# A change to a kernel

A Trainium2 kernel in Tile for eight cores. Each change is traced through the code before it is run; then its result is given, and at the end why.

## The inputs

From the reference program:

~~~python
kernel_name = 'mk_early_fusion_d1_tok_img768_r4_0e612b'
~~~

The reference program's inputs, by name, type and shape, before any split over the cores:

~~~text
x: bfloat16 [32, 3, 224, 224]
txt: bfloat16 [32, 77, 192]
L0_tok_W: bfloat16 [192, 3, 16, 16]
L0_tok_b: bfloat16 [192]
L0_attn_dw_w: bfloat16 [192, 1, 9]
L0_attn_pw_w: bfloat16 [12, 16, 16]
L0_attn_pw_b: bfloat16 [192]
L0_attn_ak_w: bfloat16 [12, 9, 16]
L0_attn_ak_b: bfloat16 [108]
L0_attn_pt_w: bfloat16 [192, 192]
L0_attn_pt_b: bfloat16 [192]
L0_ffn_Wg: bfloat16 [192, 8]
L0_ffn_W1: bfloat16 [8, 192, 1024]
L0_ffn_W2: bfloat16 [8, 512, 192]
~~~

## The kernel

This version passes the check below. Parts that the changes do not touch are left out, as marked.

~~~python
import numpy as np
import ml_dtypes
import concourse.bass as bass
import concourse.tile as tile
from concourse import mybir
from concourse.libnrt import PhysicalAddress
from concourse.replica_groups import get_dma_mask_from_physical
from concourse.libnrt import logical_to_physical_core_id
BF = mybir.dt.bfloat16
F32 = mybir.dt.float32
U32 = mybir.dt.uint32
I32 = mybir.dt.int32
ALU = mybir.AluOpType
ACTF = mybir.ActivationFunctionType
AX = mybir.AxisListType
NB = 4
L = 333
D = 192
T = 111
NT = 3
H = 12
KK = 9
IPG = 16
E = 8
HF = 512
CAP = int(1.2 * 32 * L / E)
REG = 768
CH = 256
RW = 196
BIG = 1 << 20
W = 400
def input_shard_spec():
    c = ("core_a", "core_b", "hbm")
    return {"x": (c, None, None, None), "txt": (c, None, None)}
def _hilbert(p):
    n = 1 << p
    pts = np.zeros((n * n, 2), dtype=np.int32)
    for d in range(n * n):
# ... lines 39 to 51 left out
        pts[d] = (x, y)
    return pts
def _consts():
    c = {}
# ... lines 56 to 85 left out
    c["mk"] = mk
    val = np.zeros((128, 256), np.float32)
    val[0, 0:T] = 1
    val[0, 128:256] = 1
    c["val"] = val
    io = np.tile(np.arange(8, dtype=np.float32), (128, 1))
    z = np.zeros((128, 3 * 384), np.float32)
    z[0:98] = c["pm"]
    a = np.concatenate([si, mk, io], axis=1)
    b2 = np.concatenate([z, ut, val], axis=1)
    return (np.ascontiguousarray(a).astype(ml_dtypes.bfloat16),
            np.ascontiguousarray(b2).astype(ml_dtypes.bfloat16))
BIAS = [0.02 * i for i in range(40)]
class Plan:
    HOP = 0.15
    def __init__(self, slots):
        self.free = {}
        self.slots = {k: [0.0] * n for k, n in slots.items()}
        self.done = {}
        self.live = []
        self.table = "exp"
        self.banks = list(range(slots["mm"]))
        self.cur = None
        self.fill = None
    def take(self):
        k = self.banks.pop(0)
        self.cur["banks"].append(k)
        return k
    def start(self, it):
        op = it["next"]
        if op[0] == "wait":
            if any(k not in self.done for k in op[1]):
                return None
            return max([it["t"]] + [self.done[k] for k in op[1]])
        if op[0] == "acq":
            h = sorted(self.slots[op[1]])
            return None if len(h) < op[2] else max(it["t"], h[op[2] - 1])
        if op[0] == "lat":
            return it["t"]
        return max(it["t"] + self.HOP, self.free.get(op[0], 0.0))
    def step(self, it):
        t = self.start(it)
# ... lines 128 to 130 left out
        elif op[0] == "lat":
            t += op[1]
        elif op[0] != "wait":
            if op[0] == "PE" and self.fill:
                self.fill(t - self.free["PE"])
            t += op[1]
            if len(op) > 2 and op[2] != self.table:
                t += 1.3
                self.table = op[2]
# ... lines 140 to 142 left out
    def pull(self, it):
        self.cur = it
        while True:
            op = it["next"] = next(it["g"], None)
            if op is not None and op[0] == "rel":
                if op[1] == "mm":
                    self.banks += it["banks"]
                    it["banks"] = []
                self.slots[op[1]] += [it["t"]] * op[2]
            elif op is not None and op[0] == "done":
                self.done[op[1]] = it["t"] + (op[2] if len(op) > 2 else 0.0)
            else:
                return
    def add(self, *gens):
        for pr, g in gens:
            it = {"g": g, "t": 0.0, "pr": pr, "banks": []}
            self.pull(it)
            self.live.append(it)
    def run(self, until=lambda: False):
        while not until():
            self.live = [it for it in self.live if it["next"] is not None]
            if not self.live:
                return
            c = [(self.start(it), i) for i, it in enumerate(self.live)]
            i = min((t + self.live[i]["pr"], i) for t, i in c if t is not None)[1]
            self.step(self.live[i])
def kernel(tc: tile.TileContext, ins: dict, outs: list) -> None:
# ... lines 170 to 172 left out
    V, A, G, P, S = nc.vector, nc.scalar, nc.gpsimd, nc.tensor, nc.sync
# ... lines 174 to 186 left out
    er = np.tile(np.arange(8, dtype=np.float32) * REG, (128, 1))
# ... lines 188 to 192 left out
    xd = [nc.dram_tensor(f"xd{q}", [E * REG, RW], BF) for q in range(2)]
    yd = [nc.dram_tensor(f"yd{q}", [2 * L * 2, 192], BF) for q in range(2)]
    import contextlib
    with contextlib.ExitStack() as es:
# ... lines 197 to 200 left out
        fk = es.enter_context(tc.sbuf_pool(name="ffn", bufs=3))
        f6 = es.enter_context(tc.sbuf_pool(name="ffn6", bufs=6))
        f4 = es.enter_context(tc.sbuf_pool(name="ffn4", bufs=4))
# ... lines 204 to 207 left out
        def ct(name, shape, dt=BF):
            return cp.tile(shape, dt, name=name)
        big = ct("big", [128, 8 * NB * NT * 192])
        RV = big[:].rearrange("p (r f) -> p r f", r=8)
        X = [big[:, b * 3136:(b + 1) * 3136].rearrange("p (h w) -> p h w", h=14) for b in range(NB)]
        Wn = big[:, 12544:14080].rearrange("p (c f) -> p c f", c=2)
        Wp = big[:, 14080:15616].rearrange("p (c j o) -> p c j o", c=2, j=8)
        WT = big[0:96, 16128:18176].rearrange("p (j o) -> p j o", j=8)
# ... lines 216 to 219 left out
        ident = si[:, 8:136]
# ... lines 221 to 223 left out
        def load_x(b, sh, eng):
            for c in range(3):
                eng.dma_start(X[b][48 * sh + c * 16:48 * sh + c * 16 + 16, :, 0:224 - 8 * sh],
                              xin[b, c].rearrange("(ph py) w -> py ph w", py=16)[:, :, 8 * sh:224])
        def shift_x(b):
            flat = big[:, b * 3136:(b + 1) * 3136]
            S.dma_start(flat[48:96, 0:3128], flat[0:48, 8:3136])
# ... lines 231 to 263 left out
        akn = ct("akn", [108, 16])
        G.dma_start(akn[:], ins["L0_attn_ak_w"].rearrange("h k i -> (h k) i"))
        ptn = ct("ptn", [128, 2, 192])
        A.dma_start(ptn[:, 0, :], ins["L0_attn_pt_w"][0:128])
        A.dma_start(ptn[0:64, 1, :], ins["L0_attn_pt_w"][128:192])
        with nc.allow_non_contiguous_dma(reason="small"):
            G.dma_start(pwb[:, 0:1], pb[0:128])
# ... lines 271 to 273 left out
        akbr = ct("akbr", [1, 108])
        G.dma_start(akbr[:], ins["L0_attn_ak_b"].rearrange("(o a) -> o a", o=1))
        ptbr = ct("ptbr", [1, 192])
        G.dma_start(ptbr[:], ins["L0_attn_pt_b"].rearrange("(o a) -> o a", o=1))
        tkt = ct("tkt", [128, 2, NT, 2], I32)
        S.dma_start(tkt[:], dr_tk.rearrange("p (a t k) -> p a t k", a=2, t=NT))
# ... lines 280 to 282 left out
        rmask = ct("rmask", [1, 128], F32)
        S.dma_start(rmask[:], dr_mask[bass.ds(pid, 1), :])
        WG = ct("WG", [128, 2, 8])
        G.memset(WG[0:64, 1, :], 0.0)
        S.dma_start(WG[:, 0, :], ins["L0_ffn_Wg"][0:128])
        S.dma_start(WG[64:128, 1, :], ins["L0_ffn_Wg"][128:192])
        HB = [ct(f"HB{b}", [128, NT, 192]) for b in range(NB)]
        XT0 = [ct(f"XT0_{b}", [128, W]) for b in range(NB)]
        XT1 = [ct(f"XT1_{q}", [128, W]) for q in range(NB // 2)]
        XN = [ct(f"XN{b}", [128, 640]) for b in range(NB)]
        H2 = HB
        XK = [ct(f"XK{b}", [128, NT, 2, RW]) for b in range(NB)]
# ... lines 295 to 302 left out
            V.memset(XK[b][:, :, :, 194:196], 0.0)
            G.tensor_copy(XK[b][:, :, :, 192:194].bitcast(I32), tkt[:, b % 2].unsqueeze(3))
        OSB = ct("OSB", [128, NB, NT, 192])
        mh = ct("mh", [128, NT], F32)
        V.memset(mh[:], -0.5)
        TT = NB * NT
        OH = ct("OH", [128, TT, 16])
        WW = ct("WW", [128, TT, 2], F32)
        PS = ct("PS", [128, TT, 16], F32)
        DS = ct("DS", [128, TT, 2], U32)
        MM = [pmm.tile([128, 512], F32, name=f"mm{i}") for i in range(4)]
        turn = [0, 0]
        plan = Plan({"mm": 4, "tp": 2, "ff": 2, "img": 3, "exp": 6, "xg": 4, "act": 4, "xs": 8, "pr": 4})
        for m in MM:
            V.memset(m[:], 0.0)
        def warm(us):
            if us > 0.4 and plan.banks:
                for _ in range(int(0.6 * us / 0.067)):
                    P.matmul(MM[plan.banks[0]][:, 0:128], lhsT=zz[:], rhs=zz[:], start=True, stop=True)
        plan.fill = warm
        def bank():
            return MM[plan.take()][:]
        def bank2():
            return bank().rearrange("p (a f) -> p a f", a=2)
        SL = [ct(f"SL{i}", [128, 2, 256]) for i in range(3)]
        for t_ in SL:
            G.memset(t_[:], 0.0)
        CW = ct("CW", [128, 9, 2, 128])
        AK = ct("AK", [128, 3, 108])
        AKB = ct("AKB", [128, 108])
        PTW = ct("PTW", [128, 3, 192])
        PTB = ct("PTB", [128, 192])
# ... lines 335 to 342 left out
        CA = {}
# ... lines 344 to 347 left out
        ET = mybir.EngineType
        with tc.manual_schedule(engines={ET.PE, ET.DVE}):
            for s in range(2):
                V.tensor_copy(Wp[:, :, :, 48 * s:48 * s + 48],
                              Wn.rearrange("p c (r s j) -> p c s j r", s=2, j=8)[:, :, s])
            for _ in range(44):
                P.matmul(MM[0][:, 0:128], lhsT=zz[:], rhs=zz[:], start=True, stop=True)
            for c in range(2):
                for h in range(2):
                    tp = ptp.tile([128, 1024], BF, name="tp")
                    for i in range(4):
                        P.transpose(tp[0:96, i * 128:(i + 1) * 128], Wp[:, c, 4 * h + i, :], ident)
                    V.tensor_copy(WT[:, 4 * h:4 * h + 4, c * 128:(c + 1) * 128], tp[0:96, 0:512].rearrange("p (j o) -> p j o", j=4))
            V.tensor_copy(tokbf[:], tokb[:])
        W1 = ct("W1", [128, E, 1024])
        W1c = ct("W1c", [128, E, 512])
        W2 = ct("W2", [128, E, 4, 192])
        for e in range(E):
            S.dma_start(W1[:, e, :], ins["L0_ffn_W1"][e, 0:128, :])
            S.dma_start(W1c[0:64, e, :], ins["L0_ffn_W1"][e, 128:192, 512:1024])
            S.dma_start(W1c[64:128, e, :], ins["L0_ffn_W1"][e, 128:192, 0:512])
            S.dma_start(W2[:, e, :, :], ins["L0_ffn_W2"][e].rearrange("(j p) d -> p j d", p=128))
        xz = ct("xz", [128, 3, RW])
        G.memset(xz[:], 0.0)
        G.memset(xz[:, :, 192:194].bitcast(I32), BIG)
        for q in range(2):
            S.dma_start(xd[q][:, :].rearrange("(p i r) w -> p i (r w)", i=16, r=3),
                        xz[:].rearrange("p r w -> p (r w)").unsqueeze(1).to_broadcast([128, 16, 3 * RW]))
        def layernorm(src, out_, nm):
            yield "DVE", 1.23
            st = sk.tile([128, NT, 6], F32, name="st" + nm)
            mv = sk.tile([128, NT, 2], F32, name="mv" + nm)
            for t in range(NT):
# ... lines 381 to 383 left out
            rs = sk.tile([128, NT], F32, name="rs" + nm)
            rv = sk.tile([128, NT], F32, name="rv" + nm)
# ... lines 386 to 389 left out
            nb = sk.tile([128, NT], F32, name="nb" + nm)
            V.scalar_tensor_tensor(nb[:], mv[:, :, 0], -1.0, rs[:], ALU.mult, ALU.mult)
            yield "ACT", 1.3
            for t in range(NT):
                A.activation(out_(t), src[:, t, :], ACTF.Identity, bias=nb[:, t:t + 1], scale=rs[:, t:t + 1])
        def three():
            x0, x1 = bank2(), bank2()
            r = [x0[:, 0, 0:192], x0[:, 1, 0:192], x1[:, 0, 0:192]]
            return tuple(r) + (x0[:, :, 0:192],)
        def evac3(dst, src):
            A.copy(dst[:, 0:2], src[3])
            A.copy(dst[:, 2], src[2])
        def front(b):
            yT = wk.tile([128, 2, 196], BF, name="yT")
            yield "wait", [f"x{b}"]
            yield "acq", "ff", 1
            yield "PE", 1.75
            yps = pff.tile([128, 512], F32, name="ff")
            xv = X[b][0:96].rearrange("p h (w j) -> p j h w", j=16)
# ... lines 409 to 413 left out
            for c in range(2):
                A.activation(yT[:, c, :], yps[:, c * 196:(c + 1) * 196], ACTF.Identity, bias=tokbf[:, c:c + 1])
            yield "rel", "ff", 1
            yield "acq", "tp", 1
            yield "PE", 0.35
            tp = ptp.tile([128, 1024], BF, name="tp")
            tpv = tp[0:98, 0:384].rearrange("p (a d) -> p a d", a=2)
# ... lines 421 to 423 left out
            yb = wk.tile([98, 2, 192], BF, name="yb")
# ... lines 425 to 441 left out
            for src, dst, r0, r1 in ((0, XT0[b], 0, 128), (lo, XT1[b // 2], qq, qq + 64)):
                yield "acq", "tp", 1
                yield "PE", 0.2
                tp = ptp.tile([128, 1024], BF, name="tp")
# ... lines 446 to 452 left out
        def prep():
            yield "wait", ["small"]
            yield "DVE", 0.55
            V.tensor_tensor(bdT[:, 0, :].rearrange("p (h i) -> p h i", i=16),
# ... lines 457 to 463 left out
            tp = ptp.tile([128, 1024], BF, name="tp")
# ... lines 465 to 481 left out
        def prep2():
            yield "wait", ["small2"]
            yield "acq", "tp", 1
            yield "PE", 0.6
            tp = ptp.tile([128, 1024], BF, name="tp")
# ... lines 487 to 506 left out
            tp = ptp.tile([128, 1024], BF, name="tp")
# ... lines 508 to 521 left out
        def conv(q):
            ca = ca_[q] = {}
            yield "wait", [f"front{2 * q}", "prepc"]
            for key, xt in (((0, XT0[2 * q])), ((1, XT0[2 * q + 1])), ((2, XT1[q]))):
                if key == 1:
                    yield "wait", [f"front{2 * q + 1}"]
                yield "acq", "ff", 1
                yield "PE", 1.5
                cps = pff.tile([128, 512], F32, name="ff")
# ... lines 531 to 540 left out
        def attn(b):
            q, p = b // 2, b % 2
            yield "wait", [f"front{2 * q}", f"front{2 * q + 1}", "prep"]
            yield "acq", "img", 1
            yield "acq", "mm", 2
# ... lines 546 to 552 left out
            vs = wk.tile([128, NT, 192], BF, name="vs")
            yield "ACT", 0.6
            evac3(vs, vps)
            yield "rel", "mm", 2
            yield "wait", [f"conv{q}"]
            ca = ca_[q]
            yield "acq", "mm", 1
# ... lines 560 to 567 left out
            mx = sk.tile([128, NT, 12], F32, name="mx")
            yield "DVE", 0.94
            V.tensor_reduce(mx[:], kps[:, 0:324].rearrange("p (t k h) -> p t h k", k=9, h=12), AX.X, ALU.max)
            ks = wk.tile([128, NT, 9, 12], F32, name="ks")
            V.tensor_tensor(ks[:], kview, mx[:].unsqueeze(2).to_broadcast([128, NT, 9, 12]), ALU.subtract)
            ex = wk.tile([128, NT, 9, 12], BF, name="ex")
# ... lines 574 to 577 left out
            sm = sk.tile([128, NT, 12], F32, name="sm")
            V.tensor_reduce(sm[:], ex[:].rearrange("p t k h -> p t h k"), AX.X, ALU.add)
            rc = sk.tile([128, NT, 12], BF, name="rc")
            with nc.allow_low_precision(reason="softmax weights are bf16"):
                V.reciprocal(rc[:], sm[:])
            wt = wk.tile([128, NT, 9, 12], BF, name="wt")
# ... lines 584 to 592 left out
            ws = wk.tile([128, 9, NT, 12], BF, name="ws")
# ... lines 594 to 599 left out
            P.matmul(aps[3], lhsT=ident, rhs=HB[b][:, 0:2, :].rearrange("p t (h d) -> p t d h", d=16), start=True, stop=False)
            P.matmul(aps[2], lhsT=ident, rhs=HB[b][:, 2, :].rearrange("p (h d) -> p d h", d=16), start=True, stop=False)
            last = [max(x for x in range(9) if ((6 - x) % 3 == 2) == w) for w in (False, True)]
            for u in range(NT):
                yield "acq", "pr", 1
                yield "DVE", 0.97
                pr = pk.tile([128, 9, 16, 12], BF, name="pr")
                V.tensor_tensor(pr[:], vs[:, u, :].rearrange("p (d h) -> p d h", h=12).unsqueeze(1).to_broadcast([128, 9, 16, 12]),
                                ws[:, :, u, :].unsqueeze(2).to_broadcast([128, 9, 16, 12]), ALU.mult)
                yield "PE", 0.95
                for k in range(9):
                    t = (u - k + 4) % 3
                    s = (t + k - 4 - u) // 3
                    P.matmul(aps[t], lhsT=si[:, 8 + s:136 + s], rhs=pr[:, k, :, :], start=False, stop=(u == 2 and k == last[t == 2]))
                yield "rel", "pr", 1
            yield "ACT", 0.6
            A.copy(H2[b][:, 0:2].rearrange("p t (h d) -> p t d h", d=16), aps[3].rearrange("p t (d h) -> p t d h", h=12))
            A.copy(H2[b][:, 2].rearrange("p (h d) -> p d h", d=16), aps[2].rearrange("p (d h) -> p d h", h=12))
            yield "rel", "img", 1
            yield "rel", "mm", 2
            yield from layernorm(H2[b], lambda t: XK[b][:, t, 0, 0:192], "2")
            x2 = wk.tile([128, 2, NT, 128], BF, name="x2")
            for c in range(2):
                yield "acq", "tp", 1
                yield "PE", 0.2
                tp = ptp.tile([128, 1024], BF, name="tp")
                for t in range(NT):
                    P.transpose(tp[:, t * 128:t * 128 + 128], XK[b][:, t, 0, c * 64:c * 64 + 128], ident)
                yield "ACT", 0.38
                A.copy(x2[:, c, :, :], tp[:, 0:384].rearrange("p (t n) -> p t n", t=NT))
                yield "rel", "tp", 1
            yield "acq", "mm", 1
            yield "PE", 0.2
            lps = bank()
            for t in range(NT):
# ... lines 635 to 637 left out
            lg = sk.tile([128, NT, 8], F32, name="lg")
            V.tensor_copy(lg[:], lps[:, 0:24].rearrange("p (t e) -> p t e", t=NT))
            m8 = sk.tile([128, NT, 8], F32, name="m8")
            i8 = sk.tile([128, NT, 8], U32, name="i8")
            for t in range(NT):
                V.max(m8[:, t, :], lg[:, t, :])
            for t in range(NT):
                V.max_index(i8[:, t, :], m8[:, t, :], lg[:, t, :])
            ts = slice(b * NT, (b + 1) * NT)
            fi = sk.tile([128, NT, 2], F32, name="fi")
            V.tensor_tensor(WW[:, ts, 0], m8[:, :, 1], m8[:, :, 0], ALU.subtract)
            V.tensor_copy(fi[:], i8[:, :, 0:2])
            oh = OH[:, ts, :].rearrange("p t (k e) -> p t k e", k=2)
            V.tensor_tensor(oh, fi[:].unsqueeze(3).to_broadcast([128, NT, 2, 8]),
                            io8.unsqueeze(1).unsqueeze(1).to_broadcast([128, NT, 2, 8]), ALU.is_equal)
            yield "rel", "mm", 1
            yield "acq", "mm", 1
            yield "PE", 0.25
            pps = bank()
            def rep(tt, n):
                return OH[0:T, tt, :].unsqueeze(1).to_broadcast([T, n, 16])
            mms = [(ut[0:T, 0:128], rep(b * NT + u, NT), 0) for u in range(NT)]
            mms += [(ident[0:T], rep(b * NT + u, NT - 1 - u), u + 1) for u in range(NT - 1)]
            if p:
                mms += [(ut[0:T, 128:256], rep((b - 1) * NT + u, NT), 0) for u in range(NT)]
            for i, (l_, r_, t0) in enumerate(mms):
                P.matmul(pps[:, t0 * 16:48], lhsT=l_, rhs=r_, start=(i == 0), stop=(i == len(mms) - 1))
            yield "DVE", 1.25
            V.tensor_copy(PS[:, ts, :], pps[:, 0:48].rearrange("p (t f) -> p t f", t=NT))
            sp = sk.tile([128, NT, 8], F32, name="sp")
            V.tensor_tensor(sp[:], PS[:, ts, 0:8], PS[:, ts, 8:16], ALU.add)
            V.tensor_tensor(sp[:], sp[:], ert.unsqueeze(1).to_broadcast([128, NT, 8]), ALU.add)
            sq = sk.tile([128, NT, 2, 8], F32, name="sq")
            V.tensor_tensor(sq[:], oh, sp[:].unsqueeze(2).to_broadcast([128, NT, 2, 8]), ALU.mult)
            sd = sk.tile([128, NT, 2], F32, name="sd")
            V.tensor_reduce(sd[:], sq[:], AX.X, ALU.add)
            V.tensor_copy(DS[:, ts, :], sd[:])
            yield "rel", "mm", 1
            yield "done", f"route{b}"
            yield "DVE", 0.25
            V.tensor_copy(XK[b][:, :, 1, 0:192], XK[b][:, :, 0, 0:192])
            for t in range(NT):
                for k in range(2):
                    yield "POOL", 0.95
                    i_ = G.indirect_dma_start(
                        xd[q][:, :], bass.IndirectOffsetOnAxis(ap=DS[0:T, b * NT + t, k:k + 1], axis=0),
                        XK[b][0:T, t, k, :], None)
                    tc.declare_no_dep(i_.ins, group=f"xd{q}", reason="slots are distinct")
                    tc.add_to_no_dep_group(f"xd{q}", i_.ins)
            yield "done", f"disp{b}", 2.0
        XS = {}
        def loads(q):
            yield "wait", [f"disp{2 * q}", f"disp{2 * q + 1}"]
            for e in range(E):
                yield "acq", "xs", 1
                yield "SP", 0.6
                xs = XS[(q, e)] = xk.tile([128, 2, RW], BF, name="xs")
                S.dma_start(xs[:], xd[q][e * REG:e * REG + CH, :].rearrange("(p c) w -> p c w", c=2))
                yield "done", f"load{q}{e}", 2.3
        ET = mybir.EngineType
        def load_counts(engines, ap):
            return nc.values_load_multi_w_load_instructions(
                ap, engines=engines, min_val=0, max_val=2 * L, skip_runtime_bounds_check_because="counts of tokens")[1]
        CN = ct("CN", [128, 2, 8], F32)
        FL = ct("FL", [1, 2, 24], F32)
        FI = ct("FI", [1, 2, 24], F32)
        FM = ct("FM", [1, 2, 8], F32)
        FE = ct("FE", [1, 2, 8], F32)
        FN = ct("FN", [1, 4], F32)
        VT = ct("VT", [1, 2, 2, 8], I32)
        VN = ct("VN", [1, 4], I32)
        CM = ct("CM", [1, 2, 8], I32)
        def counts(q):
            yield "wait", [f"route{2 * q}", f"route{2 * q + 1}"]
            yield "acq", "mm", 1
            yield "PE", 0.4
            cps = bank()
            for k in range(2):
                for t in range(6):
                    P.matmul(cps[:, 0:8], lhsT=ut[0:T, 128:256], rhs=OH[0:T, 6 * q + t, 8 * k:8 * k + 8],
                             start=(k == 0 and t == 0), stop=(k == 1 and t == 5))
            yield "DVE", 0.8
            V.tensor_copy(CN[:, q, :], cps[:, 0:8])
            hf = sk.tile([1, 8], F32, name="hf")
            V.tensor_scalar(hf[:], CN[0:1, q, :], 0.5, 0.25, ALU.mult, ALU.add)
            V.tensor_scalar(hf[:], hf[:], 1.0, 128.0, ALU.max, ALU.min)
            V.tensor_copy(CM[:, q, :], hf[:])
            yield "rel", "mm", 1
            yield "done", f"cnt{q}"
        def shapes(q):
            yield "wait", [f"disp{2 * q + 1}", f"cnt{q}"]
            for eng, ty in ((P, ET.PE), (A, ET.Activation)):
                yield "PE" if eng is P else "ACT", 1.4
                c = 2 if eng is P else 4
                vals = load_counts([ty], CM[0:1, q, 0:8])
                for e in range(0, E, 4):
                    eng.move_shape([eng.shape_register(8 * q + e + i) for i in range(4)],
                                   [[(1, vals[e + i]), (128, c)] for i in range(4)])
            yield "done", f"shape{q}"
        def listing():
            yield "wait", ["cnt0", "cnt1"]
            yield "DVE", 1.3
            V.tensor_tensor(FL[:].rearrange("p q (e m) -> p q e m", m=3), CN[0:1].unsqueeze(3).to_broadcast([1, 2, 8, 3]),
                            ert_[0:1, 8:32].rearrange("p (e m) -> p e m", m=3).unsqueeze(1).to_broadcast([1, 2, 8, 3]), ALU.is_gt)
            V.tensor_tensor(FI[:], FL[:], ert_[0:1, 32:56].unsqueeze(1).to_broadcast([1, 2, 24]), ALU.mult)
            V.tensor_reduce(FN[:, 0:2], FL[:], AX.X, ALU.add)
            for q in range(2):
                V.max(FM[:, q, :], FI[:, q, :])
            V.tensor_tensor(FN[:, 2:3], FN[:, 0:1], FN[:, 1:2], ALU.add)
            V.tensor_scalar(FE[:], FM[:], 1.0 / 3.0, -0.5, ALU.mult, ALU.add)
            V.tensor_copy(VN[:, 0:3], FN[:, 0:3])
            V.tensor_scalar(FE[:], FE[:], 0.0, None, ALU.max)
            V.tensor_copy(VT[:, :, 0, :], FM[:])
            V.tensor_copy(VT[:, :, 1, :], FE[:])
            yield "done", "list"
            yield "wait", ["shape1"]
            yield "PE", 0.1
            yield "done", "branch"
        def expert(q, e):
            yield "wait", [f"load{q}{e}", f"shape{q}"]
            xs = XS[(q, e)]
            SHP, SHA = P.shape_register(8 * q + e), A.shape_register(8 * q + e)
            yield "acq", "exp", 1
            yield "acq", "xg", 1
            yield "acq", "tp", 1
            yield "PE", 0.3
            tx = ptp.tile([128, 2, 512], BF, name="tp")
            for c in range(2):
                P.transpose(tx[:, 0, c * 128:(c + 1) * 128], xs[:, c, 0:128], ident)
                for r in (0, 64):
                    P.transpose(tx[r:r + 64, 1, c * 128:(c + 1) * 128], xs[:, c, 128:192], ident)
            yield "ACT", 0.5
            xg = f4.tile([128, 2, 256], BF, name="xg")
            A.copy(xg[:], tx[:, :, 0:256])
            yield "rel", "tp", 1
            yield "acq", "act", 1
            act = f4.tile([128, 4, 256], BF, name="act")
            for j2 in range(2):
                yield "acq", "ff", 1
                yield "acq", "mm", 1
                yield "PE", 0.6
                gp = pff.tile([128, 2, 256], F32, name="ff")
                hp = bank2()
                pair = ((gp, 512, 0), (hp, 0, 64))
                def cols(ap):
                    return ap.rearrange("p (c n) -> p c n", c=2).shape_from_register(SHP)
                for i in range(2):
                    for dst, off, r in pair:
                        j = (2 * j2 + i) * 128
                        P.matmul(dst[:, i, :], W1c[r:r + 64, e, j:j + 128], xg[r:r + 64, 1, :], start=(i == 0), stop=False)
                for i in range(2):
                    for dst, off, r in pair:
                        j = off + (2 * j2 + i) * 128
                        P.matmul(cols(dst[:, i, :]), W1[:, e, j:j + 128], cols(xg[:, 0, :]), start=False, stop=(i == 1))
                yield "ACT", 0.31, "silu"
                turn[1] += 1
                sl = SL[turn[1] % 3]
                A.activation(sl[:].rearrange("p i (c n) -> p (i c) n", c=2).shape_from_register(SHA),
                             gp[:].rearrange("p i (c n) -> p (i c) n", c=2).shape_from_register(SHA), ACTF.Silu)
                yield "rel", "ff", 1
                yield "DVE", 0.6
                V.tensor_tensor(act[:, 2 * j2:2 * j2 + 2, :], hp, sl[:], ALU.mult)
                yield "rel", "mm", 1
            yield "rel", "xg", 1
            yield "acq", "mm", 1
            yield "PE", 0.78
            yp = bank2()
            for c in range(2):
                for j in range(4):
                    P.matmul(yp[:, c, 0:192], lhsT=act[:, j, c * 128:(c + 1) * 128], rhs=W2[:, e, j, :],
                             start=(j == 0), stop=(j == 3))
            yield "DVE", 0.47
            ys = f6.tile([128, 2, 192], BF, name="ys")
            V.tensor_copy(ys[:], yp[:, :, 0:192])
            yield "rel", "act", 1
            yield "rel", "mm", 1
            for c in range(2):
                yield "POOL", 0.95
                i_ = G.indirect_dma_start(
                    yd[q][:, :], bass.IndirectOffsetOnAxis(ap=xs[:, c, 192:194].bitcast(U32), axis=0),
                    ys[:, c, :], None, oob_is_err=False)
                tc.declare_no_dep(i_.ins, group=f"yd{q}", reason="rows are distinct")
                tc.add_to_no_dep_group(f"yd{q}", i_.ins)
            yield "rel", "exp", 1
            yield "rel", "xs", 1
            yield "done", f"exp{q}{e}", 2.0
        vx = ct("vx", [128, 2, RW])
        vg = ct("vg", [128, 3, 256])
        G.memset(vg[:], 0.0)
        va = ct("va", [128, 4, 256])
        vl = ct("vl", [128, 256])
        vy = ct("vy", [128, 2, 192])
        man = [ET.PE, ET.Activation, ET.DVE, ET.Pool]
        def load_int(ap, hi):
            return nc.values_load(ap, min_val=0, max_val=hi, skip_runtime_bounds_check_because="computed in range")
        def overflow():
            v = load_int(VN[0:1, 2:3], 10)
            B0, B1 = [MM[i] for i in plan.banks[:2]]
            with tc.If(v > 0):
                for q in range(2):
                    n = load_int(VN[0:1, q:q + 1], 5)
                    with tc.For_i(0, n) as i:
                        c_ = load_int(VT[0:1, q, 0, bass.ds(i, 1)], 23)
                        e = load_int(VT[0:1, q, 1, bass.ds(i, 1)], 7)
                        rows = bass.ds(c_ * CH, CH)
                        G.dma_start(vx[:], xd[q][rows, :].rearrange("(p c) w -> p c w", c=2))
                        tx = B0[:].bitcast(BF).rearrange("p (h f) -> p h f", h=2)
                        for c in range(2):
                            P.transpose(tx[:, 0, c * 128:(c + 1) * 128], vx[:, c, 0:128], ident)
                            for r in (0, 64):
                                P.transpose(tx[r:r + 64, 1, c * 128:(c + 1) * 128], vx[:, c, 128:192], ident)
                        A.copy(vg[:, 0, :], tx[:, 0, 0:256])
                        A.copy(vg[0:64, 1, :], tx[0:64, 1, 0:256])
                        A.copy(vg[64:128, 2, :], tx[64:128, 1, 0:256])
                        for j in range(4):
                            for dst, off, r in ((B0, 512, 1), (B1, 0, 2)):
                                P.matmul(dst[:, 0:256], lhsT=W1[:, bass.ds(e, 1), off + j * 128:off + (j + 1) * 128].rearrange("p a f -> p (a f)"),
                                         rhs=vg[:, 0, :], start=True, stop=False)
                                P.matmul(dst[:, 0:256], lhsT=W1c[:, bass.ds(e, 1), j * 128:(j + 1) * 128].rearrange("p a f -> p (a f)"),
                                         rhs=vg[:, r, :], start=False, stop=True)
                            A.activation(vl[:], B0[:, 0:256], ACTF.Silu)
                            V.tensor_tensor(va[:, j, :], B1[:, 0:256], vl[:], ALU.mult)
                        yp = B0[:].rearrange("p (c f) -> p c f", c=2)
                        for c in range(2):
                            for j in range(4):
                                P.matmul(yp[:, c, 0:192], lhsT=va[:, j, c * 128:(c + 1) * 128],
                                         rhs=W2[:, bass.ds(e, 1), j, :].rearrange("p a f -> p (a f)"),
                                         start=(j == 0), stop=(j == 3))
                        V.tensor_copy(vy[:], yp[:, :, 0:192])
                        for c in range(2):
                            G.indirect_dma_start(
                                yd[q][:, :], bass.IndirectOffsetOnAxis(ap=vx[:, c, 192:194].bitcast(U32), axis=0),
                                vy[:, c, :], None, oob_is_err=False)
        WE = ct("WE", [128, TT, 2], F32)
        onef = ct("onef", [1, 128], F32)
        G.memset(onef[:], 1.0)
        def capacity():
            yield "wait", ["cnt0", "cnt1"]
            yield "acq", "mm", 1
            yield "PE", 0.4
            cps_ = bank()
            for t in range(TT):
# ... lines 880 to 886 left out
            V.tensor_tensor(cnt[:], ch[0:1, 0, :], ch[0:1, 1, :], ALU.add)
            yield "rel", "mm", 1
            every = ct("every", [1, 8, 16], F32)
            yield "ACT", 0.25, "silu"
            th = ct("th", [128, TT], F32)
            A.activation(th[:], WW[:, :, 0], ACTF.Tanh, scale=0.5)
            yield "DVE", 0.15
            V.tensor_scalar(WE[:, :, 1], th[:], 0.5, 0.5, ALU.mult, ALU.add)
            V.tensor_scalar(WE[:, :, 0], th[:], -0.5, 0.5, ALU.mult, ALU.add)
            yield "wait", ["disp3"]
            yield "POOL", 1.0
            cc = ccs[0] = es.enter_context(tc.collective(replica_groups=[list(range(8))], shared_outs=[every[:], RV], sems=4))
# ... lines 899 to 902 left out
            em = ct("em", [1, 8, 16], F32)
            V.tensor_tensor(em[:], every[:], rmask[:].rearrange("p (r f) -> p r f", r=8), ALU.mult)
            bs = ct("bs", [1, 16], F32)
            V.tensor_reduce(bs[:], em[:].rearrange("p r f -> p f r"), AX.X, ALU.add)
            yield "acq", "mm", 1
            yield "PE", 0.1
            bps = bank()
            P.matmul(bps[:, 0:16], lhsT=onef[:], rhs=bs[:], start=True, stop=True)
            yield "DVE", 1.75
            base = ct("base", [128, 2, 16], F32)
# ... lines 913 to 915 left out
            V.tensor_tensor(pos[:].rearrange("p (a t) f -> p a t f", a=2), PS[:].rearrange("p (a t) f -> p a t f", a=2),
                            base[:].unsqueeze(2).to_broadcast([128, 2, 6, 16]), ALU.add)
            V.tensor_tensor(pos[:], pos[:], OH[:], ALU.mult)
            kp = ct("kp", [128, TT, 2], F32)
            V.tensor_reduce(kp[:], pos[:].rearrange("p t (k e) -> p t k e", k=2), AX.X, ALU.add)
# ... lines 921 to 925 left out
        def combine(b):
            q, p = b // 2, b % 2
            yield "wait", ["over"] + [f"exp{q}{e}" for e in range(E)]
            yield "SP", 0.4
            yy = pk.tile([128, 9, 16, 12], BF, name="pr")[:].rearrange("p a b c -> p (a b c)")[:, 0:1152].rearrange("p (t k d) -> p t k d", t=NT, k=2)
            S.dma_start(yy[0:T].rearrange("p t k d -> p (t k d)"),
                        yd[q][p * 2 * L:(p + 1) * 2 * L, :].rearrange("(p r) d -> p (r d)", p=T))
            yield "lat", 2.2
            yield "wait", ["cap"]
            ac = wk.tile([128, NT, 192], BF, name="ac")
            yield "ACT", 1.04
            for t in range(NT):
                A.activation(yy[0:T, t, 1, :], yy[0:T, t, 1, :], ACTF.Copy, scale=WE[0:T, b * NT + t, 1:2])
            yield "DVE", 1.1
            for t in range(NT):
                V.scalar_tensor_tensor(ac[0:T, t, :], yy[0:T, t, 0, :], WE[0:T, b * NT + t, 0:1], H2[b][0:T, t, :], ALU.mult, ALU.add)
            yield "DVE", 0.4
            V.tensor_tensor(OSB[0:T, b], ac[0:T], yy[0:T, :, 1, :], ALU.add)
            yield "done", f"comb{b}"
        ov = out.rearrange("(r b) (p t) d -> b p r (t d)", b=NB, t=NT)
        def arms(engines):
            for arm in tc.SwitchCoreId(engines, n=256):
                me = arm.logical % 8
                l0 = arm.logical - me
                yield arm, me, [logical_to_physical_core_id(l0 + r, arm.node_id_4) for r in range(8)]
        def send(arm, me, phys, sem, b0, b1):
            pa = PhysicalAddress.from_phys(phys[0], node_id=arm.node_id_4)
            ccs[0].remote_dma(RV[0:T, me, b0 * 576:b1 * 576], OSB[0:T, b0:b1].rearrange("p b t d -> p (b t d)"),
                          remote_sem=ccs[0].sems[sem], pid=pa.pnc, routing_id=pa.rid,
                          dma_engine_mask=get_dma_mask_from_physical(phys[me], phys[0]))
        def store(phys, sem, b0, b1):
            tot = 0
            for r in range(1, 8):
                tot += bin(get_dma_mask_from_physical(phys[r], phys[0])).count("1")
            for b in range(b0, b1):
                S.dma_start(ov[b, :, 0], OSB[0:T, b].rearrange("p t d -> p (t d)"))
            ccs[0].wait_inc(ccs[0].sems[sem], tot, acquire=[RV[:, :, b0 * 576:b1 * 576]])
            for b in range(b0, b1):
                S.dma_start(ov[b, :, 1:8], RV[0:T, 1:8, b * 576:(b + 1) * 576])
        Pool, SP = mybir.EngineType.Pool, mybir.EngineType.SP
        def stream(*gens):
            for g in gens:
                yield from g
        ET = mybir.EngineType
        plan.done.update(x0=18.0, x1=22.3, x2=26.5, x3=27.5, small=18.0, small2=22.0)
        plan.free.update(PE=17.9, ACT=20.0, DVE=18.5, POOL=25.0)
        with tc.manual_schedule(engines=set(man)):
            gens = [front(0), front(1), prep(), prep2(), conv(0), attn(0), attn(1), front(2), front(3), conv(1),
                    attn(2), attn(3), counts(0), shapes(0), loads(0), *[expert(0, e) for e in range(E)],
                    counts(1), shapes(1), listing(), capacity(), loads(1), *[expert(1, e) for e in range(E)],
                    combine(0), combine(1), combine(2), combine(3)]
            plan.add(*zip(BIAS, gens))
            plan.run(lambda: "branch" in plan.done and len(plan.banks) >= 2)
        overflow()
        plan.done["over"] = 0.0
        with tc.manual_schedule(engines=set(man)):
            plan.run(lambda: "comb1" in plan.done)
        for arm, me, phys in arms([Pool, SP]):
            if me:
                send(arm, me, phys, 0, 0, 2)
            else:
                ccs[0].wait_entry_barrier(synchronizes=[RV])
                store(phys, 0, 0, 2)
        with tc.manual_schedule(engines=set(man)):
            plan.run()
        for arm, me, phys in arms([Pool, SP]):
            if me:
                send(arm, me, phys, 1, 2, 3)
                send(arm, me, phys, 2, 3, 4)
# ... lines 995 to 998 left out
~~~

## The check

Each version is built for the chip and then run in the instruction-level simulator with its race detector on. The run must end, and the outputs must be finite and agree with the reference within bounds. A version can fail by a data race, a semaphore race, a deadlock, NaN or inf, wrong values, a read of memory that it has not written, or a refusal by the build. The simulator fills memory that was never written with NaN and refuses most reads of bytes that still belong to an earlier tile. Tile gives a tile its slot at its first write; tiles of one tag take their slots in the order in which the code first writes them, while other ready work may be reordered; a deadlock over slots is found when the kernel is built.

## Change 1, to the kernel above

~~~diff
--- before.py
+++ after.py
@@ -95,7 +95,12 @@
     b2 = np.concatenate([z, ut, val], axis=1)
     return (np.ascontiguousarray(a).astype(ml_dtypes.bfloat16),
             np.ascontiguousarray(b2).astype(ml_dtypes.bfloat16))
-BIAS = [0.02 * i for i in range(40)]
+BIAS = [
+        0.749, 0.438, 0.741, 0.469, 0.408, 0.661, 0.523, 0.831, 0.628, 0.974, 0.708,
+        0.663, 1.255, 1.47, 1.502, 0.748, 0.905, 0.653, 0.65, 0.341, 0.641, 0.726,
+        0.651, 0.638, 0.784, 2.557, 0.832, 1.295, 0.537, 0.841, 0.734, 1.086, 0.784,
+        0.653, 0.774, 0.716, 0.758, 0.0, 0.671, 2.567,
+        ]
 class Plan:
     HOP = 0.15
     def __init__(self, slots):
@@ -312,7 +317,7 @@
         DS = ct("DS", [128, TT, 2], U32)
         MM = [pmm.tile([128, 512], F32, name=f"mm{i}") for i in range(4)]
         turn = [0, 0]
-        plan = Plan({"mm": 4, "tp": 2, "ff": 2, "img": 3, "exp": 6, "xg": 4, "act": 4, "xs": 8, "pr": 4})
+        plan = Plan({"mm": 4, "tp": 2, "ff": 2, "img": 3, "exp": 6, "xg": 4, "act": 3, "xs": 8, "pr": 4})
         for m in MM:
             V.memset(m[:], 0.0)
         def warm(us):
@@ -359,13 +364,12 @@
                         P.transpose(tp[0:96, i * 128:(i + 1) * 128], Wp[:, c, 4 * h + i, :], ident)
                     V.tensor_copy(WT[:, 4 * h:4 * h + 4, c * 128:(c + 1) * 128], tp[0:96, 0:512].rearrange("p (j o) -> p j o", j=4))
             V.tensor_copy(tokbf[:], tokb[:])
-        W1 = ct("W1", [128, E, 1024])
-        W1c = ct("W1c", [128, E, 512])
+        W1 = ct("W1", [128, E, 2, 1024])
+        G.memset(W1[0:64, :, 1, :], 0.0)
         W2 = ct("W2", [128, E, 4, 192])
         for e in range(E):
-            S.dma_start(W1[:, e, :], ins["L0_ffn_W1"][e, 0:128, :])
-            S.dma_start(W1c[0:64, e, :], ins["L0_ffn_W1"][e, 128:192, 512:1024])
-            S.dma_start(W1c[64:128, e, :], ins["L0_ffn_W1"][e, 128:192, 0:512])
+            S.dma_start(W1[:, e, 0, :], ins["L0_ffn_W1"][e, 0:128, :])
+            S.dma_start(W1[64:128, e, 1, :], ins["L0_ffn_W1"][e, 128:192, :])
             S.dma_start(W2[:, e, :, :], ins["L0_ffn_W2"][e].rearrange("(j p) d -> p j d", p=128))
         xz = ct("xz", [128, 3, RW])
         G.memset(xz[:], 0.0)
@@ -651,6 +655,9 @@
             V.tensor_tensor(oh, fi[:].unsqueeze(3).to_broadcast([128, NT, 2, 8]),
                             io8.unsqueeze(1).unsqueeze(1).to_broadcast([128, NT, 2, 8]), ALU.is_equal)
             yield "rel", "mm", 1
+            yield "done", f"oh{b}"
+            if p:
+                yield "wait", [f"oh{b - 1}"]
             yield "acq", "mm", 1
             yield "PE", 0.25
             pps = bank()
@@ -763,32 +770,28 @@
             yield "PE", 0.3
             tx = ptp.tile([128, 2, 512], BF, name="tp")
             for c in range(2):
-                P.transpose(tx[:, 0, c * 128:(c + 1) * 128], xs[:, c, 0:128], ident)
-                for r in (0, 64):
-                    P.transpose(tx[r:r + 64, 1, c * 128:(c + 1) * 128], xs[:, c, 128:192], ident)
+                for h in range(2):
+                    P.transpose(tx[:, h, c * 128:(c + 1) * 128], xs[:, c, h * 64:h * 64 + 128], ident)
             yield "ACT", 0.5
             xg = f4.tile([128, 2, 256], BF, name="xg")
             A.copy(xg[:], tx[:, :, 0:256])
             yield "rel", "tp", 1
             yield "acq", "act", 1
-            act = f4.tile([128, 4, 256], BF, name="act")
+            act = fk.tile([128, 4, 256], BF, name="act")
             for j2 in range(2):
                 yield "acq", "ff", 1
                 yield "acq", "mm", 1
-                yield "PE", 0.6
+                yield "PE", 0.7
                 gp = pff.tile([128, 2, 256], F32, name="ff")
                 hp = bank2()
-                pair = ((gp, 512, 0), (hp, 0, 64))
-                def cols(ap):
-                    return ap.rearrange("p (c n) -> p c n", c=2).shape_from_register(SHP)
-                for i in range(2):
-                    for dst, off, r in pair:
-                        j = (2 * j2 + i) * 128
-                        P.matmul(dst[:, i, :], W1c[r:r + 64, e, j:j + 128], xg[r:r + 64, 1, :], start=(i == 0), stop=False)
-                for i in range(2):
-                    for dst, off, r in pair:
-                        j = off + (2 * j2 + i) * 128
-                        P.matmul(cols(dst[:, i, :]), W1[:, e, j:j + 128], cols(xg[:, 0, :]), start=False, stop=(i == 1))
+                for dst, off in ((gp, 512), (hp, 0)):
+                    for i in range(2):
+                        j = 2 * j2 + i
+                        for c in range(2):
+                            P.matmul(dst[:, i, :].rearrange("p (c n) -> p c n", c=2).shape_from_register(SHP),
+                                     W1[:, e, c, off + j * 128:off + (j + 1) * 128],
+                                     xg[:, c, :].rearrange("p (c n) -> p c n", c=2).shape_from_register(SHP),
+                                     start=(c == 0), stop=(c == 1))
                 yield "ACT", 0.31, "silu"
                 turn[1] += 1
                 sl = SL[turn[1] % 3]
@@ -822,11 +825,11 @@
             yield "rel", "xs", 1
             yield "done", f"exp{q}{e}", 2.0
         vx = ct("vx", [128, 2, RW])
-        vg = ct("vg", [128, 3, 256])
-        G.memset(vg[:], 0.0)
-        va = ct("va", [128, 4, 256])
-        vl = ct("vl", [128, 256])
-        vy = ct("vy", [128, 2, 192])
+        spare = CW[:].rearrange("p a b c -> p (a b c)")
+        vg = spare[:, 0:512].rearrange("p (a f) -> p a f", a=2)
+        va = spare[:, 512:1536].rearrange("p (a f) -> p a f", a=4)
+        vl = spare[:, 1536:1792]
+        vy = spare[:, 1792:2176].rearrange("p (a f) -> p a f", a=2)
         man = [ET.PE, ET.Activation, ET.DVE, ET.Pool]
         def load_int(ap, hi):
             return nc.values_load(ap, min_val=0, max_val=hi, skip_runtime_bounds_check_because="computed in range")
@@ -843,27 +846,23 @@
                         G.dma_start(vx[:], xd[q][rows, :].rearrange("(p c) w -> p c w", c=2))
                         tx = B0[:].bitcast(BF).rearrange("p (h f) -> p h f", h=2)
                         for c in range(2):
-                            P.transpose(tx[:, 0, c * 128:(c + 1) * 128], vx[:, c, 0:128], ident)
-                            for r in (0, 64):
-                                P.transpose(tx[r:r + 64, 1, c * 128:(c + 1) * 128], vx[:, c, 128:192], ident)
-                        A.copy(vg[:, 0, :], tx[:, 0, 0:256])
-                        A.copy(vg[0:64, 1, :], tx[0:64, 1, 0:256])
-                        A.copy(vg[64:128, 2, :], tx[64:128, 1, 0:256])
+                            for h in range(2):
+                                P.transpose(tx[:, h, c * 128:(c + 1) * 128], vx[:, c, h * 64:h * 64 + 128], ident)
+                        A.copy(vg, tx[:, :, 0:256])
                         for j in range(4):
-                            for dst, off, r in ((B0, 512, 1), (B1, 0, 2)):
-                                P.matmul(dst[:, 0:256], lhsT=W1[:, bass.ds(e, 1), off + j * 128:off + (j + 1) * 128].rearrange("p a f -> p (a f)"),
-                                         rhs=vg[:, 0, :], start=True, stop=False)
-                                P.matmul(dst[:, 0:256], lhsT=W1c[:, bass.ds(e, 1), j * 128:(j + 1) * 128].rearrange("p a f -> p (a f)"),
-                                         rhs=vg[:, r, :], start=False, stop=True)
-                            A.activation(vl[:], B0[:, 0:256], ACTF.Silu)
-                            V.tensor_tensor(va[:, j, :], B1[:, 0:256], vl[:], ALU.mult)
+                            for dst, off in ((B0, 512), (B1, 0)):
+                                for c in range(2):
+                                    P.matmul(dst[:, 0:256], lhsT=W1[:, bass.ds(e, 1), c, off + j * 128:off + (j + 1) * 128].rearrange("p a f -> p (a f)"),
+                                             rhs=vg[:, c, :], start=(c == 0), stop=(c == 1))
+                            A.activation(vl, B0[:, 0:256], ACTF.Silu)
+                            V.tensor_tensor(va[:, j, :], B1[:, 0:256], vl, ALU.mult)
                         yp = B0[:].rearrange("p (c f) -> p c f", c=2)
                         for c in range(2):
                             for j in range(4):
                                 P.matmul(yp[:, c, 0:192], lhsT=va[:, j, c * 128:(c + 1) * 128],
                                          rhs=W2[:, bass.ds(e, 1), j, :].rearrange("p a f -> p (a f)"),
                                          start=(j == 0), stop=(j == 3))
-                        V.tensor_copy(vy[:], yp[:, :, 0:192])
+                        V.tensor_copy(vy, yp[:, :, 0:192])
                         for c in range(2):
                             G.indirect_dma_start(
                                 yd[q][:, :], bass.IndirectOffsetOnAxis(ap=vx[:, c, 192:194].bitcast(U32), axis=0),
~~~

### Trace

1. The diff, hunk by hunk.
 - `BIAS`: 40 new numbers replace `0.02 * i`; they set the order in which `Plan.run` writes the instructions.
 - `Plan`: the slots of "act" go from 4 to 3.
 - `W1` becomes [128, E, 2, 1024], with a Pool memset of `W1[0:64, :, 1, :]`; `W1c` goes; the weight DMAs change.
 - `attn`: new "done" `oh{b}`, and a wait on `oh{b-1}` when p is 1.
 - `expert`: full 128-column transposes; `act` moves to pool `fk` (bufs=3); the gate and up matmuls are all register-shaped.
 - `vg`, `va`, `vl`, `vy` become views of `CW`.
 - `overflow`: follows the new `W1` and the new views.

2. Space per partition. `W1` goes from 16384 to 32768 B, and `W1c` frees 8192 B. The four scratch tiles free 1536+2048+512+768 = 4864 B. `act` goes from 4·2048 to 3·2048 B, which frees 2048 B. The net growth is 1280 B. Pool declarations are left out, so a total cannot be formed; the growth is small.

3. Is the contraction still 192 features? With h=1 the transpose takes `xs[:, c, 64:192]`, so `xg[0:64, 1]` holds features 64..127 and `xg[64:128, 1]` holds 128..191. `W1[64:128, e, 1, :]` is loaded from rows 128:192, and `G.memset(W1[0:64, :, 1, :], 0.0)` zeroes the half that meets the repeated features. The memset and the DMA cover different partitions. The sum is right, and every weight byte has a writer.

4. Accumulation bits. Per bank the order is i=0,c=0 (start), i=0,c=1, i=1,c=0 (start), i=1,c=1. The Trainium skill's PSUM page says that a start matmul clears the bits of the whole bank and keeps the data. The i=0 group is finished when i=1 clears its bits, so no partial sum is lost.

5. Does the DVE read columns of `hp` that no matmul now writes? Yes: `V.tensor_tensor(act[...], hp, sl[:], ALU.mult)` reads all 256 columns per half, while the register-shaped matmul of count n writes n of each 128. The old `W1c` matmul wrote all of them. The bank is an `MM` tile, written in full by `V.memset(m[:], 0.0)`, and later by matmuls of finite data; `SL` is zeroed too. The stale product reaches only slots past the count. Their index is `BIG` from `xz`, and the scatter has `oob_is_err=False`, so these rows are dropped. `gp` is read only through `SHA`, hence only where written. This closes.

6. `act` slots. At most three experts hold "act", which is acquired before `fk.tile` and released after the `yp` matmuls and the copy to `ys`; `fk` has bufs=3. A holder needs "ff" and "mm". Printed holders of those end with PE, ACT or DVE work; some holders in `conv` and `attn` are in lines left out. No cycle appears in the printed lines.

7. `CW` as scratch: 9·2·128 = 2304 elements, and the views end at 2176. `overflow` is written after "branch", which needs `shape1`, hence `disp3`, hence `attn(3)`, which waits on `conv1`; conv 0 is needed likewise through `counts(0)`. So the reads of `CW` come earlier in program order, and Tile orders the overwrite. `vg` is wholly written by `A.copy(vg, tx[:, :, 0:256])`, so its lost memset is not missed.

8. `oh` wait: `attn(1)` reads `OH` of b-1 in `mms` when p is 1. With a new order that could precede its write; `yield "wait", [f"oh{b - 1}"]` closes it. `attn(0)` does not wait on `attn(1)` for this, so no loop is added.

9. Which generator gets which bias? There are 11+11+11+7 = 40 numbers. The gens are 10 up to `conv(1)`, then 5 to `loads(0)` (15), 8 experts (23), 5 to `loads(1)` (28), 8 experts (36), 4 combines (40). So `combine(0)` has index 36, bias 0.758, and `combine(1)` has index 37, bias 0.0. `combine(2)` has 0.671 and `combine(3)` 2.567.

10. Does any line need `combine(0)` written before `comb1` is done? The second run stops at `plan.run(lambda: "comb1" in plan.done)`. Then `send(arm, me, phys, 0, 0, 2)` reads `OSB[0:T, 0:2]`, and `store(phys, 0, 0, 2)` reads `OSB[0:T, b]` for b=0 and 1. Neither tests `comb0`.

11. Run the two by hand. Both wait on "over" and the same `exp0*`, so both have the same start t0. Keys are start + bias, with units in µs after t0.
 - `combine(1)`: wait key 0; SP key 0.15, ends 0.55; lat key 0.55, ends 2.75.
 - `combine(0)`: wait key 0.758; SP starts 0.55, ends 0.95; lat ends 3.15; its "cap" wait has key 3.908.
 - With "cap" done and engines free, `combine(1)` takes ACT at 2.90, ending 3.94; DVE from 4.09 to 5.19; second DVE key 5.34.
 - `combine(0)` takes ACT at 3.94 (key 4.70), ending 4.98; its first DVE starts at 5.19 with key 5.95.
 5.34 is below 5.95, so `combine(1)` takes its last DVE step and sets `comb1` before `combine(0)` has written its `V.scalar_tensor_tensor`.

12. Could contention or a late "cap" turn this round? On a busy engine both starts are the same free time or later, and 0.758 then favours `combine(1)`. After the first DVE step of `combine(1)` ending at D, its second has key max(D+0.15, free), while `combine(0)` still has two DVE steps, the first with key at least D+0.758. Other experts' steps move both alike. A late "cap" gives both the same start. The bookkeeping end of `step` is left out, but the printed `start` and `run` give this order. With the old bias, `combine(0)` was ahead by 0.02 at every stage.

13. So the sends and stores of b=0 stand in program order before `V.tensor_tensor(OSB[0:T, b], ...)` for b=0. Tile takes dependencies from that order: the write waits for the reads, and the reads have no writer. After `OSB = ct(...)` the next printed lines fill `mh`, and no printed line fills `OSB`. The bytes read for b=0 were never written; the simulator holds NaN there.

14. Weighing. Steps 3 to 8 close; the stale `hp` columns are closed by the `MM` memsets and `BIG`. Step 13 holds on every schedule of the plan and is met at the first send or store. The forecast is a read of never-written `OSB` bytes; its visible form may be NaN in the output.

Verdict before the run: it reads memory that it has not written, or goes out of bounds (chance of passing: 8 in 100).

### Result

The version read memory that it had not written, or went out of bounds.

~~~text
concourse.bass_interp.WorkerFailure: Worker process crashed during simulation: 1 (exit code 1)
Worker 1 raised RuntimeError: Attempt to read data for sbuf tensor OSB_238 (id: 44) accessed memory that's uninitialized
~~~

## Trying a fix

Step 13 found it. The message's OSB_238 (id 44) is the tile OSB, and worker 1 likely meets it in its `store` of block 0. The new biases 0.758 and 0.0 set it off; the stop condition must name comb0 as well as comb1.

~~~diff
--- before.py
+++ after.py
@@ -979,5 +979,5 @@
         plan.done["over"] = 0.0
         with tc.manual_schedule(engines=set(man)):
-            plan.run(lambda: "comb1" in plan.done)
+            plan.run(lambda: "comb0" in plan.done and "comb1" in plan.done)
         for arm, me, phys in arms([Pool, SP]):
             if me:
~~~

Both blocks of OSB are now written in program order before the first send and store, whatever the biases; the last plan.run() already finishes blocks 2 and 3. No tile or space is added. comb0 needs the same exp0 marks and cap as comb1, so no new wait arises. What remains is a second fault in the unprinted pool sizes or in the reordered schedule, such as a slot deadlock; the first failure did get past the build. Chance of passing: 88 in 100.

The patched version passed the check.

The pass confirms that naming `comb0` cures this fault; it was not run on a chip. The patch keeps the whole change and adds no needless order, since the first `send` and `store` take both blocks. The other stop has a like gap: "branch" reaches `disp3` through `shape1`, yet names none of `disp0` to `disp2`, while `overflow` reads both `xd`. That order still rests on the biases.

## Why change 1 failed

The rule comes from the code, and the runs bear it out: the write of a block must be emitted before its reader, because Tile takes dependencies from program order. Before the change, the biases 0.72 and 0.74 let `combine(0)` finish first; the stop condition never required it. On a chip, stale SBUF bytes would be sent for batch 0 and never resent (not run): harm, as the code shows.

The trace in hindsight. The forecast was right, by the real cause. Step 10 found the unguarded `comb0`; steps 9 and 11 decided it, and their count of 40 biases and their keys recompute.

Step 12 is false in "ahead by 0.02 at every stage". On the same model with biases 0.72 and 0.74, `combine(0)`'s second DVE step has key 6.06 and `combine(1)`'s first has 5.93, so `combine(1)` leads there by 0.13. `combine(0)` still takes its last DVE step first, with key 7.01 against 7.18.

Steps 6 and 7 rested partly on left-out lines of `attn`, `conv` and `prep`. The patched version keeps their hunks and passes as a whole; no run tested them alone.

To carry over. When a change retunes the priorities of a scheduler that emits instructions, list every stop condition and check that it names, or reaches through the waits of what it names, each producer whose output the code emitted after it reads, not just the one that used to finish last.
